# Attention prologue and the hand-over to the feed-forward phase: splitting the first xT across two engines, and moving the final wait for the context stores

A Trainium2 kernel in raw Bass, reviewed for correctness before it was run.

## The reference

~~~python
import numpy as np
import jax
import jax.numpy as jnp
def _softmax(x, axis=-1):
    return jax.nn.softmax(x, axis=axis)
def _gelu(x):
    return jax.nn.gelu(x, approximate=True)
def _silu(x):
    return jax.nn.silu(x)
def _sigmoid(x):
    return jax.nn.sigmoid(x)
def _layernorm(x, axis=-1, eps=1e-05):
    m = jnp.mean(x, axis=axis, keepdims=True)
    v = jnp.var(x, axis=axis, keepdims=True)
    return (x - m) / jnp.sqrt(v + eps)
def _scatter_add(tgt, idx, src, axis=0):
    return tgt.at[idx].add(src)
def _segment_sum(src, seg, n):
    return jax.ops.segment_sum(src, seg, n)
kernel_name = 'mk_adj_resnorm_d1_adj_r2_423bc6'
def setup_inputs(seed: int=0):
    np.random.seed(seed)
    _w = jnp.asarray
    def _rec_inputs():
        import jax
        import jax.numpy as jnp
        _gk = jax.random.key(seed)
        x = -0.0001538 + 1 * jax.random.normal(jax.random.fold_in(_gk, 1), (16, 512, 384), jnp.float32)
        _a = jax.random.bernoulli(jax.random.fold_in(_gk, 2), 0.0078125, (16, 512, 512))
        _a = jnp.logical_or(_a, jnp.swapaxes(_a, -1, -2))
        _a = jnp.logical_or(_a, jnp.eye(512, dtype=bool))
        _af = _a.astype(jnp.float32)
        _af = _af * jax.random.uniform(jax.random.fold_in(_gk, 3), (16, 512, 512), jnp.float32, 0.05, 5.06092)
        adj = _af
        return (x, adj)
    x, adj = _rec_inputs()
    def _L0_gnn_setup():
        import jax, jax.numpy as jnp
        import numpy as np
        D_MODEL = 384
        NHEADS = 8
        D_FF = 1536
        B, N = (8, 512)
        EPS = 1e-06
        def _rmsnorm(x, alpha, gamma):
            x = x * jax.lax.rsqrt(jnp.mean(x * x, axis=-1, keepdims=True) + EPS)
            return alpha * x + gamma
        key = jax.random.key(seed)
        ks = jax.random.split(key, 10)
        d, f = (D_MODEL, D_FF)
        s = 1.0 / np.sqrt(d)
        inp = {'x': jax.random.normal(ks[0], (B, N, d), dtype=jnp.float32), 'attn_bias': jax.random.normal(ks[1], (B, N, N), dtype=jnp.float32), 'wq': jax.random.normal(ks[2], (d, d), dtype=jnp.float32) * s, 'bq': jnp.zeros((d,), jnp.float32), 'wk': jax.random.normal(ks[3], (d, d), dtype=jnp.float32) * s, 'bk': jnp.zeros((d,), jnp.float32), 'wv': jax.random.normal(ks[4], (d, d), dtype=jnp.float32) * s, 'bv': jnp.zeros((d,), jnp.float32), 'wo': jax.random.normal(ks[5], (d, d), dtype=jnp.float32) * s, 'bo': jnp.zeros((d,), jnp.float32), 'w1': jax.random.normal(ks[6], (d, f), dtype=jnp.float32) * s, 'b1': jnp.zeros((f,), jnp.float32), 'w2': jax.random.normal(ks[7], (f, d), dtype=jnp.float32) * (1.0 / np.sqrt(f)), 'b2': jnp.zeros((d,), jnp.float32), 'alpha1': jnp.ones((d,), jnp.float32), 'gamma1': jnp.ones((d,), jnp.float32), 'alpha2': jnp.ones((d,), jnp.float32), 'gamma2': jnp.ones((d,), jnp.float32)}
        return inp
    _L0_gnn_all = _L0_gnn_setup()
    _L0_gnn_in = {k: v for k, v in _L0_gnn_all.items() if k in ('wq', 'bq', 'wk', 'bk', 'wv', 'bv', 'wo', 'bo', 'w1', 'b1', 'w2', 'b2', 'alpha1', 'gamma1', 'alpha2', 'gamma2')}
    del _L0_gnn_all
    return {'x': x, 'adj': adj, 'L0_gnn_wq': _L0_gnn_in['wq'], 'L0_gnn_bq': _L0_gnn_in['bq'], 'L0_gnn_wk': _L0_gnn_in['wk'], 'L0_gnn_bk': _L0_gnn_in['bk'], 'L0_gnn_wv': _L0_gnn_in['wv'], 'L0_gnn_bv': _L0_gnn_in['bv'], 'L0_gnn_wo': _L0_gnn_in['wo'], 'L0_gnn_bo': _L0_gnn_in['bo'], 'L0_gnn_w1': _L0_gnn_in['w1'], 'L0_gnn_b1': _L0_gnn_in['b1'], 'L0_gnn_w2': _L0_gnn_in['w2'], 'L0_gnn_b2': _L0_gnn_in['b2'], 'L0_gnn_alpha1': _L0_gnn_in['alpha1'], 'L0_gnn_gamma1': _L0_gnn_in['gamma1'], 'L0_gnn_alpha2': _L0_gnn_in['alpha2'], 'L0_gnn_gamma2': _L0_gnn_in['gamma2']}
def reference(x, adj, L0_gnn_wq, L0_gnn_bq, L0_gnn_wk, L0_gnn_bk, L0_gnn_wv, L0_gnn_bv, L0_gnn_wo, L0_gnn_bo, L0_gnn_w1, L0_gnn_b1, L0_gnn_w2, L0_gnn_b2, L0_gnn_alpha1, L0_gnn_gamma1, L0_gnn_alpha2, L0_gnn_gamma2):
    import jax
    import jax.numpy as jnp
    def _L0_gnn_ref(x, attn_bias, wq, bq, wk, bk, wv, bv, wo, bo, w1, b1, w2, b2, alpha1, gamma1, alpha2, gamma2):
        import jax, jax.numpy as jnp
        import numpy as np
        D_MODEL = 384
        NHEADS = 8
        D_FF = 1536
        B, N = (8, 512)
        EPS = 1e-06
        def _rmsnorm(x, alpha, gamma):
            x = x * jax.lax.rsqrt(jnp.mean(x * x, axis=-1, keepdims=True) + EPS)
            return alpha * x + gamma
        b, n, d = x.shape
        h = NHEADS
        dh = d // h
        scaling = dh ** (-0.5)
        def split_heads(t):
            return t.reshape(b, n, h, dh).transpose(0, 2, 1, 3)
        q = split_heads(x @ wq + bq)
        k = split_heads(x @ wk + bk)
        v = split_heads(x @ wv + bv)
        scores = jnp.einsum('bhqd,bhkd->bhqk', q, k) * scaling
        scores = scores + attn_bias[:, None, :, :]
        attn = jax.nn.softmax(scores, axis=-1)
        ctx = jnp.einsum('bhij,bhjd->bhid', attn, v)
        ctx = ctx.transpose(0, 2, 1, 3).reshape(b, n, d)
        attn_out = ctx @ wo + bo
        x = _rmsnorm(x + attn_out, alpha1, gamma1)
        ff = jax.nn.silu(x @ w1 + b1) @ w2 + b2
        x = _rmsnorm(x + ff, alpha2, gamma2)
        return x
    x = _layernorm(x + _L0_gnn_ref(x, adj, L0_gnn_wq, L0_gnn_bq, L0_gnn_wk, L0_gnn_bk, L0_gnn_wv, L0_gnn_bv, L0_gnn_wo, L0_gnn_bo, L0_gnn_w1, L0_gnn_b1, L0_gnn_w2, L0_gnn_b2, L0_gnn_alpha1, L0_gnn_gamma1, L0_gnn_alpha2, L0_gnn_gamma2), axis=-1)
    return x
_drawn_inputs = setup_inputs
def setup_inputs(seed=0):
    import zlib
    import numpy as np
    out = dict(_drawn_inputs(seed))
    spreads = {'L0_gnn_bq': (0.0, 0.8),
     'L0_gnn_bk': (0.0, 0.8),
     'L0_gnn_bv': (0.0, 0.1),
     'L0_gnn_bo': (0.0, 0.1),
     'L0_gnn_b1': (0.0, 0.34),
     'L0_gnn_b2': (0.0, 0.1),
     'L0_gnn_alpha1': (1.0, 0.2),
     'L0_gnn_gamma1': (1.0, 0.2),
     'L0_gnn_alpha2': (1.0, 0.2),
     'L0_gnn_gamma2': (1.0, 0.2)}
    factors = {}
    for name, (base, spread) in spreads.items():
        noise = np.random.default_rng([zlib.crc32(name.encode()), seed]).standard_normal(out[name].shape)
        drawn = base * np.exp(spread * noise) if base else spread * noise
        out[name] = jnp.asarray(drawn.astype(out[name].dtype))
    for name, factor in factors.items():
        out[name] = (out[name] * factor).astype(out[name].dtype)
    return out
~~~

## The kernel before

This version passed the check below.

Parts that the change does not touch are left out, as marked.

~~~python
from contextlib import ExitStack
import concourse.bass as bass
from concourse import mybir
FP32 = mybir.dt.float32
FP32R = mybir.dt.float32r
ALU = mybir.AluOpType
ACT = mybir.ActivationFunctionType
P = 128
B, N, D = 16, 512, 384
H = 8
DH = D // H
F = 1536
TT = N // P
KT = D // P
JT = F // P
LAST = B - 1
EPS_RMS = 1e-6
EPS_LN = 1e-5
BIG = 3.0e38
DMA = 16
def pieces_of_head(h):
    out, f, end = [], h * DH, (h + 1) * DH
# ... lines 23 to 30 left out
LO = 64
V_COLS = LO + DH
STACK_DMAS = [2 * len(heads_of_tile(t)) for t in range(KT)]
PAIRS = 2 * H
AHEAD = 3
SIDE = {0: ["k2"], 1: ["v0", "v1"], 2: ["v2", "v3"], 6: ["q0"], 8: ["k0"], 10: ["q1"], 12: ["k1"], 14: ["q2"]}
XT_AT = (2, 3, 4)
PROLOGUE_USES = ["q0", "k0", "q1", "k1", "q2"]
PARTS_HI = {"q": (0, 2), "k": (0,)}
PROJECTIONS = [f"{kind}{t}" for t in range(KT) for kind in "qk"]
SHARED_USES = [s for p in range(PAIRS) for s in ([f"pv{(p // 2 - 1) % H}"] if p % 2 else []) + SIDE.get(p, [])]
# ... lines 42 to 51 left out
    return (PROLOGUE_USES if prologue else SHARED_USES).index(step) % 2
def use_before(step, b):
    at = SHARED_USES.index(step)
    for s in SHARED_USES[at % 2:at:2][::-1]:
        if not left_out(s, b):
            return s, batch_of(s, b)
    if isinstance(b, int) and b == 0:
        return PROLOGUE_USES[at % 2::2][-1], 0
    s = [s for s in SHARED_USES[at % 2::2] if not left_out(s, b - 1)][-1]
    return s, batch_of(s, b - 1)
def steps_of(p, b, kinds):
    return [(s, s[:-1], int(s[-1])) for s in SIDE.get(p, []) if s[:-1] in kinds and not left_out(s, b)]
def pair_at(b, p):
    return b + p // PAIRS, p % PAIRS // 2, p % 2
def pairs_of(b, p):
    if isinstance(b, int) and not 0 <= b + p // PAIRS < B:
        return []
    return [pair_at(b, p)]
def wait_past(eng, sem, value):
    if isinstance(value, int) and value <= 0:
        return
    eng.wait_ge(sem, value)
def wait_apart(eng, sem, value, passed):
    if isinstance(value, int):
        wait_past(eng, sem, value)
    else:
        eng.compute_val(value)
        eng.wait_ge(passed, 1)
        eng.wait_ge(sem, value)
class Shared:
    def __init__(self, nc, stack):
        def sb(name, shape, dt=FP32):
            return stack.enter_context(nc.sbuf_tensor(name, shape, dt))
        self.wo_hi = sb("wo_hi", [P, KT, D], FP32R)
        self.wo_lo = sb("wo_lo", [P, KT, D], FP32R)
        self.ctx_a = sb("ctx_a", [P, KT, N])
        self.ctx_b = sb("ctx_b", [P, KT, N])
        self.ctx_loaded = stack.enter_context(nc.semaphore("ctx_loaded"))
        self.ctx_summed = stack.enter_context(nc.semaphore("ctx_summed"))
    def load_context(self, sp, ctx_dram, b):
        for part, buf in enumerate((self.ctx_a, self.ctx_b)):
            sp.dma_start(buf[:, :, :], ctx_dram[b, part].rearrange("(k p) n -> p k n", p=P))\
              .then_inc(self.ctx_loaded, DMA)
    def sum_context(self, pool, b):
        pool.wait_ge(self.ctx_loaded, 2 * DMA * (b + 1))
        for k in range(KT):
            pool.tensor_tensor(self.ctx_a[:, k, :], self.ctx_a[:, k, :], self.ctx_b[:, k, :], ALU.add)\
                .then_inc(self.ctx_summed, 1)
def attention_phase(nc, shared, xT, adj, wq, bqT, wk, bkT, wv, bv, wo, ctx_dram):
    ctx = ExitStack()
    with ctx:
        def sb(name, shape, dt=FP32):
            return ctx.enter_context(nc.sbuf_tensor(name, shape, dt))
        def pb(name, shape):
            return ctx.enter_context(nc.psum_tensor(name, shape, FP32))
        def sem(name):
            return ctx.enter_context(nc.semaphore(name))
        w_hi = {n: sb(f"w{n}_hi", [P, KT, D], FP32R) for n in "qkv"}
        w_lo = {n: sb(f"w{n}_lo", [P, KT, D], FP32R) for n in "qkv"}
        xT_raw = sb("xT_raw", [P, KT, N])
        xT_hi = sb("xT_hi", [P, KT, N], FP32R)
        xT_lo = sb("xT_lo", [P, KT, N], FP32R)
        stage = {"q": sb("stage_q", [P, 3, N], FP32R), "k": sb("stage_k", [P, 2, N], FP32R)}
        q_both = sb("q_both", [2 * DH, H, 2, N], FP32R)
        k_hl = sb("k_hl", [2 * DH, H, N], FP32R)
        v_s = sb("v_s", [P, TT, H, V_COLS], FP32R)
        adj_s = sb("adj_s", [P, TT, N])
        adj_first = sb("adj_first", [P, 2, N])
        probs = sb("probs", [P, 8, N])
        pT_hi = sb("pT_hi", [P, 2, TT, TT, P], FP32R)
        pT_lo = sb("pT_lo", [P, 2, TT, TT, P], FP32R)
        ctx_stage = sb("ctx_stage", [P, 2, N])
        bq_c = sb("bq_c", [P, KT])
        bk_c = sb("bk_c", [P, KT])
        bv_c = sb("bv_c", [P, H])
        ident = sb("ident", [P, P])
        row_max = sb("row_max", [P, 2 * TT])
        neg_max = sb("neg_max", [P, 2 * TT])
        row_sum = sb("row_sum", [P, 2 * TT])
        inv_sum = sb("inv_sum", [P, 2 * TT])
        ps_s = [pb(f"ps_s{i}", [P, N]) for i in range(2)]
        ps_t = [pb(f"ps_t{i}", [P, 2, N]) for i in range(2)]
        ps_g = [pb(f"ps_g{i}", [P, N]) for i in range(2)]
        w_loaded = {n: sem(f"w{n}_loaded") for n in "qkv"}
        consts_loaded = sem("consts_loaded")
        xT_loaded = sem("xT_loaded")
        adj_loaded = [sem(f"adj_loaded{i}") for i in range(2)]
        adj_first_loaded = sem("adj_first_loaded")
        zeroed = sem("zeroed")
        consts_ready = sem("consts_ready")
        w_step = sem("w_step")
        w_ready = {n: sem(f"w{n}_split") for n in "qkv"}
        xT_hi_done = sem("xT_hi_done")
        xT_split = sem("xT_split")
        proj_ready = sem("proj_ready")
        proj_hi = sem("proj_hi")
        proj_lo = sem("proj_lo")
        stacked = {n: [sem(f"{n}_stacked{t}") for t in range(KT)] for n in "qk"}
        v_ready = sem("v_ready")
        v_hi_done = sem("v_hi_done")
        v_lo_done = sem("v_lo_done")
        scores_ready = sem("scores_ready")
        logits_ready = sem("logits_ready")
        neg_max_ready = sem("neg_max_ready")
        exp_done = sem("exp_done")
        inv_done = sem("inv_done")
        probs_ready = [sem(f"probs_ready{i}") for i in range(2)]
        transposed = sem("transposed")
        pT_hi_done = sem("pT_hi_done")
        pT_lo_done = sem("pT_lo_done")
        pv_ready = sem("pv_ready")
        ctx_staged = sem("ctx_staged")
        ctx_stored = [sem(f"ctx_stored{i}") for i in range(2)]
        bq_scaled = sem("bq_scaled")
        wo_loaded = sem("wo_loaded")
        wo_hi_done = sem("wo_hi_done")
        wo_split = sem("wo_split")
        wo_raw = shared.ctx_a[:, :, 0:D]
        def score_no(b, h, qt):
            return H * TT * b + TT * h + qt + 1
        def ring(h, qt):
            return (TT * h + qt) % 8
        def pair_no(b, h, pair):
            return 2 * H * b + 2 * h + pair + 1
        def proj_at(kind, t):
            return PROJECTIONS.index(f"{kind}{t}")
        def proj_no(b, kind, t):
            return 2 * KT * b + proj_at(kind, t) + 1
        def proj_hi_no(b, kind, t, parts):
            return 3 * KT * b + sum(len(PARTS_HI[s[0]]) for s in PROJECTIONS[:proj_at(kind, t)]) + parts
        def context_at(b, p):
            return pairs_of(b, p - 2) if p % 2 else []
        block = ctx.enter_context(nc.Block())
        @block.sync
        def _(sp):
            def load_xT(b):
                sp.dma_start(xT_raw[:, :, :], xT[b].rearrange("(k p) n -> p k n", p=P)).then_inc(xT_loaded, DMA)
            def load_adj(tile, b, pair, loaded):
                rows = adj[b, 2 * pair * P:2 * (pair + 1) * P, :]
                sp.dma_start(tile, rows.rearrange("(t p) k -> p t k", p=P)).then_inc(loaded, DMA)
            def load_adj_pair(b, pair):
                wait_apart(sp, logits_ready, score_no(b - 1, H - 1, 2 * pair + 1), zeroed)
                load_adj(adj_s[:, 2 * pair:2 * pair + 2, :], b, pair, adj_loaded[pair])
            def stack_projection(b, kind, t, earlier):
                if not isinstance(earlier, int) or earlier >= 0:
                    wait_apart(sp, scores_ready, score_no(earlier, heads_of_tile(t)[-1], TT - 1), zeroed)
                wait_apart(sp, proj_lo, proj_no(b, kind, t), zeroed)
                sp.wait_ge(proj_hi, proj_hi_no(b, kind, t, len(PARTS_HI[kind])))
                for h in heads_of_tile(t):
                    for tile, src, dst, n in pieces_of_head(h):
# ... lines 202 to 210 left out
            def store_context(b, h):
                sp.wait_ge(ctx_staged, H * b + h + 1)
                for part, row in enumerate((0, LO)):
                    sp.dma_start(ctx_dram[b, part, h * DH:(h + 1) * DH, :],
                                 ctx_stage[row:row + DH, h % 2, :]).then_inc(ctx_stored[h % 2], DMA)
            def batch(b, last=False):
                for p in range(PAIRS):
                    if p == 0 and not last:
                        sp.wait_ge(xT_split, KT * (b + 1))
                        load_xT(b + 1)
                    if p == 1 and not last:
                        wait_apart(sp, logits_ready, score_no(b, 0, 1), zeroed)
                        load_adj(adj_first[:, :, :], b + 1, 0, adj_first_loaded)
                    if p == 1 and last:
                        sp.wait_ge(wo_split, 1)
                        for par in range(2):
                            sp.wait_ge(ctx_stored[par], 2 * DMA * H // 2)
                        shared.load_context(sp, ctx_dram, 0)
                    if p in (11, 12) and not last:
                        load_adj_pair(b + 1, p - 11)
                    for step, kind, t in steps_of(p - 1, b, "qk"):
                        of = batch_of(step, b)
                        stack_projection(of, kind, t, of - 1)
                    for of, h, _ in context_at(b, p):
                        store_context(of, h)
            wide = probs[:, :, :].rearrange("p a n -> p (a n)")
            for i, (n, w) in enumerate((("q", wq), ("k", wk), ("v", wv))):
                sp.dma_start(wide[:, i * KT * D:(i + 1) * KT * D].rearrange("p (k n) -> p k n", k=KT),
                             w.rearrange("(k p) n -> p k n", p=P)).then_inc(w_loaded[n], DMA)
                if n == "q":
                    load_xT(0)
                    sp.dma_start(bq_c[:, :], bqT).then_inc(consts_loaded, DMA)
                    sp.dma_start(bk_c[:, :], bkT).then_inc(consts_loaded, DMA)
            sp.wait_ge(zeroed, 1)
            sp.dma_start(bv_c[0:DH, :], bv).then_inc(consts_loaded, DMA)
            load_adj(adj_first[:, :, :], 0, 0, adj_first_loaded)
            load_adj(adj_s[:, 2:4, :], 0, 1, adj_loaded[1])
            load_adj(adj_s[:, 0:2, :], 0, 0, adj_loaded[0])
            sp.dma_start(wo_raw, wo.rearrange("(k p) d -> p k d", p=P)).then_inc(wo_loaded, DMA)
            for step in PROLOGUE_USES:
                stack_projection(0, step[0], int(step[1]), -1)
            batch(0)
            with sp.Fori(1, LAST) as b:
                batch(b)
            batch(LAST, last=True)
            store_context(LAST, H - 1)
            for par in range(2):
                sp.wait_ge(ctx_stored[par], 2 * DMA * B * H // 2)
        @block.gpsimd
        def _(pool):
            def xT_low(b, k):
                wait_apart(pool, xT_hi_done, KT * b + k + 1, consts_ready)
                pool.tensor_tensor(xT_lo[:, k, :], xT_raw[:, k, :], xT_hi[:, k, :].bitcast(FP32),
                                   ALU.subtract).then_inc(xT_split, 1)
            def normalise(b, h, pair):
                at = ring(h, 2 * pair + 1)
                wait_apart(pool, inv_done, pair_no(b, h, pair), consts_ready)
                pool.tensor_scalar(probs[:, at, :], probs[:, at, :], inv_sum[:, at:at + 1], None,
                                   ALU.mult).then_inc(probs_ready[1], 1)
            def batch(b, last=False):
                for p in range(PAIRS):
                    for pair in pairs_of(b, p + AHEAD - 1):
                        normalise(*pair)
                    if p in XT_AT and not last:
                        xT_low(b + 1, p - XT_AT[0])
                    if p == 6 and last:
                        shared.sum_context(pool, 0)
            pool.memset(bv_c[:, :], 0.0).then_inc(zeroed, 1)
            pool.memset(v_s[:, :, :, DH:LO].bitcast(FP32), 0.0).then_inc(consts_ready, 1)
            pool.memset(ident[:, :], 0.0).then_inc(consts_ready, 1)
            pool.wait_ge(consts_ready, 2)
            pool.affine_select(out=ident[:, :], in_=ident[:, :], compare_op=ALU.not_equal, fill=1.0,
                               base=0, pattern=[[-1, P]], channel_multiplier=1).then_inc(consts_ready, 1)
            for k in range(KT):
                xT_low(0, k)
            pool.wait_ge(wo_loaded, DMA)
            pool.tensor_copy(shared.wo_hi[:, :, :], wo_raw).then_inc(wo_hi_done, 1)
            pool.wait_ge(wo_hi_done, 1)
            pool.tensor_tensor(shared.wo_lo[:, :, :], wo_raw, shared.wo_hi[:, :, :].bitcast(FP32), ALU.subtract)\
                .then_inc(wo_split, 1)
            for p in range(AHEAD - 1):
                normalise(0, p // 2, p % 2)
            batch(0)
            with pool.Fori(1, LAST) as b:
                batch(b)
            batch(LAST, last=True)
        @block.scalar
        def _(act):
            def project_hi(b, kind, t, bank):
                act.wait_ge(proj_ready, proj_no(b, kind, t))
                if t > 0:
                    act.wait_ge(stacked[kind][t - 1], DMA * STACK_DMAS[t - 1] * (b + 1))
                else:
                    wait_past(act, stacked[kind][KT - 1], DMA * STACK_DMAS[KT - 1] * b)
                bias = bq_c if kind == "q" else bk_c
                nc.scalar.activation(stage[kind][:, 0, :], ps_g[bank][:, :], ACT.Identity,
                                     bias=bias[:, t:t + 1]).then_inc(proj_hi, 1)
                if kind == "q":
                    act.wait_ge(proj_hi, proj_hi_no(b, kind, t, 1))
                    nc.scalar.activation(stage[kind][:, 2, :], stage[kind][:, 0, :].bitcast(FP32), ACT.Copy)\
                      .then_inc(proj_hi, 1)
            def xT_high(b, k):
                act.wait_ge(xT_loaded, DMA * (b + 1))
                wait_past(act, v_ready, TT * b)
                nc.scalar.activation(xT_hi[:, k, :], xT_raw[:, k, :], ACT.Copy).then_inc(xT_hi_done, 1)
            def v_hi(b, kt):
                act.wait_ge(v_ready, TT * b + kt + 1)
                wait_past(act, pv_ready, H * b)
                nc.scalar.activation(v_s[:, kt, :, 0:DH],
                                     ps_g[shared_bank(f"v{kt}")][:, 0:D].rearrange("p (h d) -> p h d", h=H),
                                     ACT.Copy)\
                  .then_inc(v_hi_done, 1)
# ... lines 323 to 334 left out
            def stage_context(b, h):
                act.wait_ge(pv_ready, H * b + h + 1)
                wait_past(act, ctx_stored[h % 2], 2 * DMA * (H // 2 * b + h // 2))
                bank = shared_bank(f"pv{h}")
                nc.scalar.activation(ctx_stage[0:V_COLS, h % 2, :], ps_g[bank][0:V_COLS, :], ACT.Identity,
# ... lines 340 to 372 left out
            stage_context(LAST, H - 1)
        @block.vector
        def _(dve):
            def project_lo(b, kind, t, bank):
                dve.wait_ge(proj_hi, proj_hi_no(b, kind, t, 1))
                bias = bq_c if kind == "q" else bk_c
                nc.vector.scalar_tensor_tensor(out=stage[kind][:, 1, :], in0=ps_g[bank][:, :],
                                               scalar=bias[:, t:t + 1], in1=stage[kind][:, 0, :].bitcast(FP32),
                                               op0=ALU.add, op1=ALU.subtract).then_inc(proj_lo, 1)
            def v_lo(b, kt):
                dve.wait_ge(v_hi_done, TT * b + kt + 1)
                nc.vector.tensor_tensor(v_s[:, kt, :, LO:V_COLS],
                                        ps_g[shared_bank(f"v{kt}")][:, 0:D].rearrange("p (h d) -> p h d", h=H),
                                        v_s[:, kt, :, 0:DH].bitcast(FP32), ALU.subtract).then_inc(v_lo_done, 1)
            def logits(b, h, pair):
                for qt in (2 * pair, 2 * pair + 1):
# ... lines 389 to 395 left out
                    wait_apart(dve, transposed, pair_no(b, h, pair) - 4, consts_loaded)
                    nc.vector.tensor_tensor_reduce(out=probs[:, at, :], in0=ps_s[qt % 2][:, :],
                                                   in1=rows, scale=1.0, scalar=-BIG,
                                                   op0=ALU.add, op1=ALU.max,
                                                   accum_out=row_max[:, at:at + 1]).then_inc(logits_ready, 1)
            def negate_max(b, h, pair):
                at = ring(h, 2 * pair)
                dve.wait_ge(logits_ready, score_no(b, h, 2 * pair + 1))
                nc.vector.tensor_scalar(neg_max[:, at:at + 2], row_max[:, at:at + 2], -1.0, None, ALU.mult)\
                    .then_inc(neg_max_ready, 1)
            def invert_sum(b, h, pair):
                at = ring(h, 2 * pair)
                dve.wait_ge(exp_done, score_no(b, h, 2 * pair + 1))
                nc.vector.reciprocal(inv_sum[:, at:at + 2], row_sum[:, at:at + 2]).then_inc(inv_done, 1)
            def normalise(b, h, pair):
                at = ring(h, 2 * pair)
                dve.wait_ge(inv_done, pair_no(b, h, pair))
                nc.vector.tensor_scalar(probs[:, at, :], probs[:, at, :], inv_sum[:, at:at + 1], None,
                                        ALU.mult).then_inc(probs_ready[0], 1)
            def pT_low(b, h, pair):
                dve.wait_ge(pT_hi_done, pair_no(b, h, pair))
                s = slice(2 * pair, 2 * pair + 2)
                nc.vector.tensor_tensor(pT_lo[:, h % 2, s, :, :].rearrange("p q k i -> p (q k i)"),
                                        ps_t[pair][:, :, :].rearrange("p q n -> p (q n)"),
                                        pT_hi[:, h % 2, s, :, :].rearrange("p q k i -> p (q k i)").bitcast(FP32),
                                        ALU.subtract).then_inc(pT_lo_done, 1)
            def batch(b, last=False):
                for p in range(PAIRS):
                    for ahead in pairs_of(b, p + AHEAD):
                        logits(*ahead)
                    for pair in pairs_of(b, p + AHEAD - 1):
                        invert_sum(*pair)
                    for ahead in pairs_of(b, p + AHEAD):
                        negate_max(*ahead)
                    for step, kind, t in steps_of(p - 1, b, "qk"):
                        project_lo(batch_of(step, b), kind, t, shared_bank(step))
                    pT_low(b, p // 2, p % 2)
                    for pair in pairs_of(b, p + AHEAD - 1):
                        normalise(*pair)
                    for _, _, kt in steps_of(p, b, "v"):
                        v_lo(b, kt)
            wide = probs[:, :, :].rearrange("p a n -> p (a n)")
            steps = 0
            for i, n in enumerate("qkv"):
                w_raw = wide[:, i * KT * D:(i + 1) * KT * D]
                dve.wait_ge(w_loaded[n], DMA)
                if n == "q":
                    nc.vector.tensor_scalar(w_raw, w_raw, DH ** -0.5, None, ALU.mult).then_inc(w_step, 1)
                    steps += 1
                    dve.wait_ge(w_step, steps)
                hi, lo = (w[n][:, :, :].rearrange("p k n -> p (k n)") for w in (w_hi, w_lo))
                nc.vector.tensor_copy(hi, w_raw).then_inc(w_step, 1)
                steps += 1
                dve.wait_ge(w_step, steps)
                nc.vector.tensor_tensor(lo, w_raw, hi.bitcast(FP32), ALU.subtract).then_inc(w_ready[n], 1)
                if n == "k":
                    dve.wait_ge(consts_loaded, 3 * DMA)
                    nc.vector.tensor_scalar(bq_c[:, :], bq_c[:, :], DH ** -0.5, None, ALU.mult)\
                        .then_inc(bq_scaled, 1)
            dve.wait_ge(bq_scaled, 1)
            dve.wait_ge(w_ready["v"], 1)
            def prologue_lo(step):
                project_lo(0, step[0], int(step[1]), shared_bank(step, prologue=True))
            for step in PROLOGUE_USES[:-1]:
                prologue_lo(step)
            for p in range(AHEAD):
                logits(0, p // 2, p % 2)
                negate_max(0, p // 2, p % 2)
            prologue_lo(PROLOGUE_USES[-1])
            for p in range(AHEAD - 1):
                invert_sum(0, p // 2, p % 2)
                normalise(0, p // 2, p % 2)
            batch(0)
            with dve.Fori(1, LAST) as b:
                batch(b)
            batch(LAST, last=True)
        @block.tensor
        def _(pe):
            def wait_for_bank(step, b):
                user, of = use_before(step, b)
                kind, no = user[:-1], int(user[-1])
                if kind == "v":
                    pe.wait_ge(v_lo_done, TT * of + no + 1)
                elif kind == "pv":
                    pe.wait_ge(ctx_staged, H * of + no + 1)
                else:
                    pe.wait_ge(proj_lo, proj_no(of, kind, no))
            def three_passes(out, pairs, done):
                n = 0
                for (a_hi, a_lo), (b_hi, b_lo) in pairs:
                    for lhsT, rhs in ((a_hi, b_hi), (a_hi, b_lo), (a_lo, b_hi)):
                        last = nc.tensor.matmul(out, lhsT=lhsT, rhs=rhs, start=(n == 0),
                                                stop=(n == 3 * len(pairs) - 1))
                        n += 1
                last.then_inc(done, 1)
            def project(b, kind, t, bank):
                cols = slice(t * P, (t + 1) * P)
                three_passes(ps_g[bank][:, :],
                             [((w_hi[kind][:, k, cols], w_lo[kind][:, k, cols]),
                               (xT_hi[:, k, :], xT_lo[:, k, :])) for k in range(KT)], proj_ready)
            def project_v(b, kt):
                toks = slice(kt * P, (kt + 1) * P)
                three_passes(ps_g[shared_bank(f"v{kt}")][:, 0:D],
                             [((xT_hi[:, k, toks], xT_lo[:, k, toks]),
                               (w_hi["v"][:, k, :], w_lo["v"][:, k, :])) for k in range(KT)], v_ready)
            def scores(b, h, qt):
# ... lines 502 to 532 left out
            def batch(b, last=False):
                for p in range(PAIRS):
# ... lines 535 to 541 left out
                    for step, kind, t in steps_of(p, b, ("v", "q", "k")):
# ... lines 543 to 545 left out
                        else:
                            of = batch_of(step, b)
                            if t == 0 and kind == "q":
                                pe.wait_ge(xT_split, KT * (of + 1))
                            project(of, kind, t, shared_bank(step))
            pe.wait_ge(consts_ready, 3)
            pe.wait_ge(xT_split, KT)
            def prologue_project(i):
                step = PROLOGUE_USES[i]
# ... lines 555 to 571 left out
def feed_forward_phase(nc, shared, x, ctx_dram, bo, w1, b1T, w2, b2, alpha1, gamma1, alpha2, gamma2, out):
    ctx = ExitStack()
    with ctx:
        def sb(name, shape, dt=FP32):
            return ctx.enter_context(nc.sbuf_tensor(name, shape, dt))
        def pb(name, shape):
            return ctx.enter_context(nc.psum_tensor(name, shape, FP32))
        def sem(name):
            return ctx.enter_context(nc.semaphore(name))
        BUFS = 3
        wo_hi, wo_lo, ctx_a = shared.wo_hi, shared.wo_lo, shared.ctx_a
        w1_hi = sb("w1_hi", [P, KT, F], FP32R)
        w1_lo = sb("w1_lo", [P, KT, F], FP32R)
# ... lines 585 to 620 left out
        consts_ready = sem("consts2_ready")
        ctx_summed = shared.ctx_summed
        ctx_hi_done = sem("ctx_hi_done")
        ctx_split = sem("ctx_split")
# ... lines 625 to 659 left out
        JC = JT // 3
        CHUNKS = []
# ... lines 662 to 667 left out
        CHUNK_BEFORE = {3: 0, 4: 1, 5: 4}
        CHUNK_AT = {2: 3, 5: 4, 8: 5}
        CTX_AT = {3: 0, 4: 1, 5: 2}
        WO_AT = {8: 0, 9: 1, 10: 2, 11: 3}
        block = ctx.enter_context(nc.Block())
        @block.sync
        def _(sp):
# ... lines 675 to 683 left out
            def load_z_rows(b):
                sp.dma_start(z[:, :, :], rows(x[b])).then_inc(z_rows_loaded, DMA)
            def load_x1_rows(b):
                sp.dma_start(x1[:, :, :], rows(x[b])).then_inc(x1_rows_loaded, DMA)
            def store(b, t):
                sp.wait_ge(out_ready, TT * b + t + 1)
                sp.dma_start(out[b, t * P:(t + 1) * P, :], z[:, t, :]).then_inc(out_stored, DMA)
            def batch(b, first=False, last=False):
                if not last:
                    sp.wait_ge(ctx_split, KT * (b + 1))
                    shared.load_context(sp, ctx_dram, b + 1)
                if not first:
                    for t in (TT - 2, TT - 1):
                        store(b - 1, t)
                    wait_apart(sp, out_stored, DMA * TT * b, consts_loaded)
                    load_z_rows(b)
                if not last:
                    wait_apart(sp, xb2_ready, TT * (b + 1), consts_loaded)
                    wait_apart(sp, x1_transposed, KT * (b + 1), consts_loaded)
                    load_x1_rows(b + 1)
                if first:
                    load_chunk(5)
                    sp.wait_ge(chunk_lo, 6)
                    load_z_rows(b)
                for t in (0, 1):
                    store(b, t)
            load_x1_rows(0)
            load_chunk(0)
            for tile, vector in ((bo_b, bo), (alpha1_b, alpha1), (gamma1_b, gamma1)):
                sp.dma_start(tile[:, :], vector.partition_broadcast(P)).then_inc(first_consts_loaded, DMA)
            load_chunk(1)
            load_chunk(2)
            sp.dma_start(b1_c[:, :], b1T).then_inc(consts_loaded, DMA)
            for tile, vector in ((b2_b, b2), (alpha2_b, alpha2), (gamma2_b, gamma2)):
                sp.dma_start(tile[:, :], vector.partition_broadcast(P)).then_inc(consts_loaded, DMA)
            load_chunk(3)
            load_chunk(4)
            batch(0, first=True)
            with sp.Fori(1, LAST) as b:
                batch(b)
            batch(LAST, last=True)
            for t in (TT - 2, TT - 1):
                store(LAST, t)
            sp.wait_ge(out_stored, DMA * TT * B)
        @block.gpsimd
        def _(pool):
            def power(n, b, t, squared, mean_ready, done):
                wait_apart(pool, squared, TT * b + t + 1, consts_ready)
                pool.tensor_scalar(mean_sq[n][:, t:t + 1], sum_sq[n][:, t:t + 1], 1.0 / D, EPS_RMS,
                                   ALU.mult, ALU.add).then_inc(mean_ready, 1)
                pool.wait_ge(mean_ready, TT * b + t + 1)
                pool.tensor_tensor(rms[n][:, t:t + 1], mean_sq[n][:, t:t + 1], minus_half[:, t:t + 1], ALU.pow)\
                    .then_inc(done, 1)
            def inverse_std(b, t):
                wait_apart(pool, aggregated, TT * b + t + 1, consts_ready)
                pool.tensor_scalar(var_eps[:, t:t + 1], mean_var[:, t, 1:2], EPS_LN, None, ALU.add)\
                    .then_inc(var_ready, 1)
                pool.wait_ge(var_ready, TT * b + t + 1)
                pool.tensor_tensor(inv_std[:, t:t + 1], var_eps[:, t:t + 1], minus_half[:, t:t + 1], ALU.pow)\
                    .then_inc(inv_std_ready, 1)
            def add_bo(b):
                pool.wait_ge(x1_rows_loaded, DMA * (b + 1))
                for t in range(TT):
                    pool.tensor_tensor(x1[:, t, :], x1[:, t, :], bo_b[:, :], ALU.add).then_inc(xbo_ready, 1)
            def first_norm(b):
                def add_gamma(t):
                    pool.wait_ge(scaled1, TT * b + t + 1)
                    pool.tensor_tensor(x1[:, t, :], x1[:, t, :], gamma1_b[:, :], ALU.add).then_inc(x1_ready, 1)
                for t in range(TT):
                    power(0, b, t, squared1, mean1_ready, rms1_ready)
                    if t > 0:
                        add_gamma(t - 1)
                add_gamma(TT - 1)
            def batch(b, first=False, last=False):
                if not first:
                    inverse_std(b - 1, TT - 1)
                if not last:
                    shared.sum_context(pool, b + 1)
                if first:
                    pool.wait_ge(chunk_lo, W1_CHUNKS + 1)
# ... lines 764 to 793 left out
        def _(act):
# ... lines 795 to 843 left out
            batch(LAST, last=True)
        @block.vector
        def _(dve):
            def split_chunk(i):
                buf, _, hi, lo = CHUNKS[i]
                dve.wait_ge(chunk_hi, i + 1)
                nc.vector.tensor_tensor(lo, buf, hi.bitcast(FP32), ALU.subtract).then_inc(chunk_lo, 1)
            def context_low(b, k):
                dve.wait_ge(ctx_hi_done, KT * b + k + 1)
                nc.vector.tensor_tensor(ctx_lo[:, k, :], ctx_a[:, k, :], ctx_hi[:, k, :].bitcast(FP32),
                                        ALU.subtract).then_inc(ctx_split, 1)
            def first_residual(b, t):
                dve.wait_ge(wo_ready, TT * b + t + 1)
                dve.wait_ge(xbo_ready, TT * b + t + 1)
                nc.vector.tensor_tensor(x1[:, t, :], ps_x[t % 2][:, 0:D], x1[:, t, :], ALU.add)\
                    .then_inc(resid1_ready, 1)
            def first_scale(b, t):
                dve.wait_ge(rms1_ready, TT * b + t + 1)
                nc.vector.scalar_tensor_tensor(out=x1[:, t, :], in0=x1[:, t, :], scalar=rms[0][:, t:t + 1],
                                               in1=alpha1_b[:, :], op0=ALU.mult, op1=ALU.mult)\
                    .then_inc(scaled1, 1)
            def x1T_low(b, k):
                dve.wait_ge(x1T_hi_done, KT * b + k + 1)
                nc.vector.tensor_tensor(x1T_lo[:, k, :], ps_x[k][:, :], x1T_hi[:, k, :].bitcast(FP32),
                                        ALU.subtract).then_inc(x1T_lo_done, 1)
            def second_residual(b, t):
                dve.wait_ge(down_ready, TT * b + t + 1)
                dve.wait_ge(xb2_ready, TT * b + t + 1)
                nc.vector.tensor_tensor(y[:, t, :], ps_y[t % 2][:, 0:D], y[:, t, :], ALU.add)\
                    .then_inc(resid2_ready, 1)
            def second_norm(b, t):
                dve.wait_ge(rms2_ready, TT * b + t + 1)
                nc.vector.scalar_tensor_tensor(out=y[:, t, :], in0=y[:, t, :], scalar=rms[1][:, t:t + 1],
                                               in1=alpha2_b[:, :], op0=ALU.mult, op1=ALU.mult)\
                    .then_inc(scaled2, 1)
                dve.wait_ge(xg_ready, TT * b + t + 1)
                dve.wait_ge(scaled2, TT * b + t + 1)
                nc.vector.tensor_tensor(z[:, t, :], y[:, t, :], z[:, t, :], ALU.add).then_inc(summed, 1)
                dve.wait_ge(summed, TT * b + t + 1)
                nc.vector.bn_stats(stats[:, t, :], z[:, t, :]).then_inc(stats_done, 1)
                wait_apart(dve, stats_done, TT * b + t + 1, consts_loaded)
                nc.vector.bn_aggr(mean_var[:, t, :], stats[:, t, :]).then_inc(aggregated, 1)
            def finish(b, t):
                dve.wait_ge(inv_std_ready, TT * b + t + 1)
                nc.vector.tensor_scalar(z[:, t, :], z[:, t, :], mean_var[:, t, 0:1], inv_std[:, t:t + 1],
                                        ALU.subtract, ALU.mult).then_inc(out_ready, 1)
            def batch(b, first=False, last=False):
                for j in range(JT):
                    if j == 0:
                        wait_past(dve, down_ready, TT * b)
                    dve.wait_ge(hidden_ready, JT * b + j + 1)
                    nc.vector.tensor_copy(h_hi[:, j, :], hidden[:, j % BUFS, :]).then_inc(h_hi_done, 1)
                    dve.wait_ge(h_hi_done, JT * b + j + 1)
                    nc.vector.tensor_tensor(h_lo[:, j, :], hidden[:, j % BUFS, :], h_hi[:, j, :].bitcast(FP32),
                                            ALU.subtract).then_inc(h_lo_done, 1)
                    if first and j in CHUNK_AT:
                        split_chunk(CHUNK_AT[j])
# ... lines 901 to 1011 left out
def transformer_layer(nc, x, xT, adj, wq, bqT, wk, bkT, wv, bv, wo, bo, w1, b1T, w2, b2,
                      alpha1, gamma1, alpha2, gamma2, out):
    ctx_dram = nc.dram_tensor("ctx_dram", (B, 2, D, N), FP32, kind="Internal").ap()
    with ExitStack() as stack:
        shared = Shared(nc, stack)
        attention_phase(nc, shared, xT, adj, wq, bqT, wk, bkT, wv, bv, wo, ctx_dram)
        feed_forward_phase(nc, shared, x, ctx_dram, bo, w1, b1T, w2, b2, alpha1, gamma1, alpha2, gamma2, out)
def kernel(x, adj, **layer):
    import numpy as _np
# ... lines 1021 to 1035 left out
    for name, a in ins:
        arrays[f"in_{name}"] = _np.ascontiguousarray(a)
        args.append(nc.dram_tensor(f"in_{name}", a.shape, mybir.dt.from_np(a.dtype), kind="ExternalInput").ap())
    args.append(nc.dram_tensor("out_0", (B, N, D), FP32, kind="ExternalOutput").ap())
# ... lines 1040 to 1043 left out
~~~

## The change

The change shortens the kernel's start and the seam between its two phases. Two of batch 0's three xT low parts move from GpSimd to the Vector engine, right after the q weight split, so that the first projections can begin sooner. The context-store semaphores move into `Shared`. The Sync engine can then leave the attention phase without waiting for the last stores, issue the feed-forward loads, and wait for the stores just before its batch loop, ahead of any further context load.

~~~diff
--- before.py
+++ after.py
@@ -85,8 +85,9 @@
         self.wo_hi = sb("wo_hi", [P, KT, D], FP32R)
         self.wo_lo = sb("wo_lo", [P, KT, D], FP32R)
         self.ctx_a = sb("ctx_a", [P, KT, N])
         self.ctx_b = sb("ctx_b", [P, KT, N])
+        self.ctx_stored = [stack.enter_context(nc.semaphore(f"ctx_stored{i}")) for i in range(2)]
         self.ctx_loaded = stack.enter_context(nc.semaphore("ctx_loaded"))
         self.ctx_summed = stack.enter_context(nc.semaphore("ctx_summed"))
     def load_context(self, sp, ctx_dram, b):
         for part, buf in enumerate((self.ctx_a, self.ctx_b)):
@@ -160,9 +161,9 @@
         pT_hi_done = sem("pT_hi_done")
         pT_lo_done = sem("pT_lo_done")
         pv_ready = sem("pv_ready")
         ctx_staged = sem("ctx_staged")
-        ctx_stored = [sem(f"ctx_stored{i}") for i in range(2)]
+        ctx_stored = shared.ctx_stored
         bq_scaled = sem("bq_scaled")
         wo_loaded = sem("wo_loaded")
         wo_hi_done = sem("wo_hi_done")
         wo_split = sem("wo_split")
@@ -253,10 +254,8 @@
             with sp.Fori(1, LAST) as b:
                 batch(b)
             batch(LAST, last=True)
             store_context(LAST, H - 1)
-            for par in range(2):
-                sp.wait_ge(ctx_stored[par], 2 * DMA * B * H // 2)
         @block.gpsimd
         def _(pool):
             def xT_low(b, k):
                 wait_apart(pool, xT_hi_done, KT * b + k + 1, consts_ready)
@@ -280,10 +279,9 @@
             pool.memset(ident[:, :], 0.0).then_inc(consts_ready, 1)
             pool.wait_ge(consts_ready, 2)
             pool.affine_select(out=ident[:, :], in_=ident[:, :], compare_op=ALU.not_equal, fill=1.0,
                                base=0, pattern=[[-1, P]], channel_multiplier=1).then_inc(consts_ready, 1)
-            for k in range(KT):
-                xT_low(0, k)
+            xT_low(0, 0)
             pool.wait_ge(wo_loaded, DMA)
             pool.tensor_copy(shared.wo_hi[:, :, :], wo_raw).then_inc(wo_hi_done, 1)
             pool.wait_ge(wo_hi_done, 1)
             pool.tensor_tensor(shared.wo_lo[:, :, :], wo_raw, shared.wo_hi[:, :, :].bitcast(FP32), ALU.subtract)\
@@ -447,8 +445,13 @@
                 nc.vector.tensor_copy(hi, w_raw).then_inc(w_step, 1)
                 steps += 1
                 dve.wait_ge(w_step, steps)
                 nc.vector.tensor_tensor(lo, w_raw, hi.bitcast(FP32), ALU.subtract).then_inc(w_ready[n], 1)
+                if n == "q":
+                    for k in range(1, KT):
+                        dve.wait_ge(xT_hi_done, k + 1)
+                        nc.vector.tensor_tensor(xT_lo[:, k, :], xT_raw[:, k, :], xT_hi[:, k, :].bitcast(FP32),
+                                                ALU.subtract).then_inc(xT_split, 1)
                 if n == "k":
                     dve.wait_ge(consts_loaded, 3 * DMA)
                     nc.vector.tensor_scalar(bq_c[:, :], bq_c[:, :], DH ** -0.5, None, ALU.mult)\
                         .then_inc(bq_scaled, 1)
@@ -717,8 +720,10 @@
             for tile, vector in ((b2_b, b2), (alpha2_b, alpha2), (gamma2_b, gamma2)):
                 sp.dma_start(tile[:, :], vector.partition_broadcast(P)).then_inc(consts_loaded, DMA)
             load_chunk(3)
             load_chunk(4)
+            for stored in shared.ctx_stored:
+                sp.wait_ge(stored, 2 * DMA * B * H // 2)
             batch(0, first=True)
             with sp.Fori(1, LAST) as b:
                 batch(b)
             batch(LAST, last=True)
~~~

## The check

The check is the build for the chip, then a run in the instruction-level simulator with its race detector on. The run must end, and the outputs must be finite and agree with the reference within bounds. The ways it can end:

A. it passes
B. a data race: two accesses to the same memory (SBUF, PSUM or DRAM) that nothing orders, a PSUM bank conflict among them
C. a semaphore race: a wait that different increments can meet, or an increment or clear that is not ordered with a wait and can change what the wait sees
D. deadlock or hang: instructions wait on each other for ever, whether the build finds the cycle, the simulator stops, or the run times out
E. NaN or inf turns up in an output or on the way
F. wrong values: finite, but they differ from the reference by more than the check allows
G. a read of memory that was never written or still holds another tile's data, or an access out of bounds
H. the build refuses the kernel: no space, an operand or instruction that the hardware rules do not allow, or a check of the builder such as low-precision accumulation
I. the chip stops the program with an error

## The review, before the run

**xT split, batch 0.** GpSimd writes `xT_lo[:, 0, :]` and the Vector engine writes slices 1 and 2. The regions are disjoint. The Vector engine waits `xT_hi_done` at 2 and 3, and ScalarE increments it in order.

`xT_split` now has two producers, 1 + 2 = 3 increments. Both first-batch waits (`pe.wait_ge(xT_split, KT)` and SP's `KT * (b + 1)`) need 3, so no subset can meet them.

The fourth increment is GpSimd's `xT_low(1, 0)`. It needs `xT_hi_done` at 4, hence `xT_loaded` at 32, hence SP past `xT_split >= 3`. It also needs `v_ready >= 4`, hence PE past its own wait. No increment overtakes a wait.

**Reuse of the xT buffers.** `load_xT(1)` overwrites `xT_raw` only after all three low parts. ScalarE rewrites `xT_hi` after `v_ready`, and GpSimd rewrites `xT_lo` after that. Both are ordered behind the Vector engine's accesses.

**Deadlock.** The Vector engine now waits for `xT_hi_done` before it produces `bq_scaled`. This hangs only if ScalarE waits for `bq_scaled` before `xT_high(0, ·)`. That prologue is not shown. ScalarE needs the bias only in `project_hi`, so the bad order is unlikely.

**Dtypes.** The Vector subtract into FP32R has the same form as the weight split. Both SBUF inputs start at partition 0.

**Store counts.** Each parity gets 16 batches × 4 heads × 2 DMAs × 16 = 2048, which equals `2 * DMA * B * H // 2`. The semaphores live in `Shared`, so they are not released between phases. `load_context` for batch 1 comes after the moved wait, so `ctx_dram` is safe. Batch 0's context was already waited for in the last attention batch.

**SBUF across the phase boundary (least trusted).** The removed wait also protected `ctx_stage`, which the store DMAs read. It is allocated in the attention `ExitStack` and released when that phase ends. No other attention wait covers the last two stores. `stage_context(LAST, 7)` waits only for head 5, the previous user of its slot. Heads 6 and 7 can therefore still be reading slots 0 and 1. A block boundary can order the engines, but it does not replace the completion semaphore of these Sync DMAs; the Trainium skill's page "DMA: Bandwidth & Descriptors" says that only the full 16 means that all data has landed.

Offsets per partition after `Shared`, assuming allocation in order:
- Attention: `w_hi`/`w_lo` 27648, three xT buffers 18432, stages 10240, `q_both` 32768, `k_hl` 16384, `v_s` 14336, `adj_s` + `adj_first` 12288, `probs` 16384, `pT_hi` + `pT_lo` 32768. `ctx_stage` occupies 181248 to 185344.
- Feed-forward: four weight tiles 73728, `ctx_hi`/`ctx_lo` 12288, `x1` 6144, `x1T_hi`/`x1T_lo` 12288, `hidden` 6144, `h_hi`/`h_lo` 49152, `y` and `z` 12288, six broadcast vectors 9216. That is 181248 already, using shapes inferred from their uses.

The remaining tiles (`b1_c`, probably an identity, `minus_half`, `squares`, `sum_sq`, `mean_sq`, `rms`, `stats` and so on) add roughly 2400 bytes. Whatever the order, the top of the feed-forward allocation lies on slot 0 of `ctx_stage` and reaches into slot 1.

Few of those tiles could be safe there. The statistics of the second norm follow `load_chunk(5)` and `load_z_rows`, which come after the moved wait. They total about 200 bytes.

Constants, the first-norm tiles and the early DMAs have no such edge. `b1_c` is loaded by SP before the wait. The constants behind `consts_ready` and batch 0's first-norm scratch are written by engines that do not wait for the final `ctx_stored` counts. Head 6's DMA reads partitions 0–47 and 64–111, which 128-partition tiles cover. This is an unordered DMA read against a later write.

In simulated time head 6's store has probably landed, so values would likely be right. A detector that follows synchronisation should still report it. The main doubts are the unseen allocation list and how the detector treats DMA reads across the boundary.

Numerics are otherwise unchanged.

Chances: A 0.28, B 0.58, C 0.05, D 0.04, E 0.01, F 0.01, G 0.01, H 0.01, I 0.01.

Forecast: B

## The result

The version read memory that it had not written, or went out of bounds.

~~~text
RuntimeError: Attempt to read data for sbuf tensor ctx_stage (id: 29) accessed memory that's potentially conflicting with
  - ident2 (line 579, 
~~~

## The repair

A later version passed the same check. Against the failing version:

~~~diff
--- before.py
+++ after.py
@@ -80,19 +80,18 @@
         eng.wait_ge(sem, value)
 class Shared:
     def __init__(self, nc, stack):
         def sb(name, shape, dt=FP32):
             return stack.enter_context(nc.sbuf_tensor(name, shape, dt))
         self.wo_hi = sb("wo_hi", [P, KT, D], FP32R)
         self.wo_lo = sb("wo_lo", [P, KT, D], FP32R)
         self.ctx_a = sb("ctx_a", [P, KT, N])
         self.ctx_b = sb("ctx_b", [P, KT, N])
-        self.ctx_stored = [stack.enter_context(nc.semaphore(f"ctx_stored{i}")) for i in range(2)]
         self.ctx_loaded = stack.enter_context(nc.semaphore("ctx_loaded"))
         self.ctx_summed = stack.enter_context(nc.semaphore("ctx_summed"))
     def load_context(self, sp, ctx_dram, b):
         for part, buf in enumerate((self.ctx_a, self.ctx_b)):
             sp.dma_start(buf[:, :, :], ctx_dram[b, part].rearrange("(k p) n -> p k n", p=P))\
               .then_inc(self.ctx_loaded, DMA)
     def sum_context(self, pool, b):
         pool.wait_ge(self.ctx_loaded, 2 * DMA * (b + 1))
         for k in range(KT):
@@ -156,19 +155,19 @@
         neg_max_ready = sem("neg_max_ready")
         exp_done = sem("exp_done")
         inv_done = sem("inv_done")
         probs_ready = [sem(f"probs_ready{i}") for i in range(2)]
         transposed = sem("transposed")
         pT_hi_done = sem("pT_hi_done")
         pT_lo_done = sem("pT_lo_done")
         pv_ready = sem("pv_ready")
         ctx_staged = sem("ctx_staged")
-        ctx_stored = shared.ctx_stored
+        ctx_stored = [sem(f"ctx_stored{i}") for i in range(2)]
         bq_scaled = sem("bq_scaled")
         wo_loaded = sem("wo_loaded")
         wo_hi_done = sem("wo_hi_done")
         wo_split = sem("wo_split")
         wo_raw = shared.ctx_a[:, :, 0:D]
         def score_no(b, h, qt):
             return H * TT * b + TT * h + qt + 1
         def ring(h, qt):
             return (TT * h + qt) % 8
@@ -249,18 +248,20 @@
             load_adj(adj_s[:, 0:2, :], 0, 0, adj_loaded[0])
             sp.dma_start(wo_raw, wo.rearrange("(k p) d -> p k d", p=P)).then_inc(wo_loaded, DMA)
             for step in PROLOGUE_USES:
                 stack_projection(0, step[0], int(step[1]), -1)
             batch(0)
             with sp.Fori(1, LAST) as b:
                 batch(b)
             batch(LAST, last=True)
             store_context(LAST, H - 1)
+            for par in range(2):
+                sp.wait_ge(ctx_stored[par], 2 * DMA * B * H // 2)
         @block.gpsimd
         def _(pool):
             def xT_low(b, k):
                 wait_apart(pool, xT_hi_done, KT * b + k + 1, consts_ready)
                 pool.tensor_tensor(xT_lo[:, k, :], xT_raw[:, k, :], xT_hi[:, k, :].bitcast(FP32),
                                    ALU.subtract).then_inc(xT_split, 1)
             def normalise(b, h, pair):
                 at = ring(h, 2 * pair + 1)
                 wait_apart(pool, inv_done, pair_no(b, h, pair), consts_ready)
@@ -715,20 +716,18 @@
             for tile, vector in ((bo_b, bo), (alpha1_b, alpha1), (gamma1_b, gamma1)):
                 sp.dma_start(tile[:, :], vector.partition_broadcast(P)).then_inc(first_consts_loaded, DMA)
             load_chunk(1)
             load_chunk(2)
             sp.dma_start(b1_c[:, :], b1T).then_inc(consts_loaded, DMA)
             for tile, vector in ((b2_b, b2), (alpha2_b, alpha2), (gamma2_b, gamma2)):
                 sp.dma_start(tile[:, :], vector.partition_broadcast(P)).then_inc(consts_loaded, DMA)
             load_chunk(3)
             load_chunk(4)
-            for stored in shared.ctx_stored:
-                sp.wait_ge(stored, 2 * DMA * B * H // 2)
             batch(0, first=True)
             with sp.Fori(1, LAST) as b:
                 batch(b)
             batch(LAST, last=True)
             for t in (TT - 2, TT - 1):
                 store(LAST, t)
             sp.wait_ge(out_stored, DMA * TT * B)
         @block.gpsimd
         def _(pool):
~~~

## Which parts matter

Each of these was run through the same check:

- only the part of the repair at lines 165 to 165 (from `ctx_stored = shared.ctx_stored`) of the failing version: was refused by the build ("AssertionError: semaphore name "ctx_stored0" already allocated /   line 1045, in kernel: transformer_layer(nc, *args) /   line 1022, in transformer_layer: attention_phase(nc, shared, xT, adj, wq, bqT, wk, bkT, wv, bv, wo, ctx_dram)")
- only the part of the repair at lines 258 to 258 (from `@block.gpsimd`) of the failing version: passed the check
- only the part of the repair at lines 724 to 725 (from `for stored in shared.ctx_stored:`) of the failing version: read memory that it had not written, or went out of bounds, as before

## Why

The fault is the removal of the last two lines of Sync's attention program:

`for par in range(2):`
`    sp.wait_ge(ctx_stored[par], 2 * DMA * B * H // 2)`

Those waits looked like protection for `ctx_dram` only. They also guarded the source of the stores. `ctx_stage` is allocated through the attention phase's `sb` helper, so it belongs to that phase's `ExitStack`. Its bytes are free for the feed-forward phase once the stack closes.

The events in the failing version are as follows; the third happens when the kernel is built, the others when it runs.

1. ScalarE stages the last head with `stage_context(LAST, H - 1)`. Sync's `sp.wait_ge(ctx_staged, H * b + h + 1)` then asks for 8·15 + 7 + 1 = 128. That says the data is in `ctx_stage`, not that any DMA has read it.
2. Sync issues the two DMAs of head 7 and reaches the end of its program. Head 6's stores have no later completion wait in the attention phase either. `stage_context(LAST, 7)` uses slot 1 and waits only for its previous user, head 5.
3. While the kernel is being built, `attention_phase` returns and its stack is released. `feed_forward_phase` allocates its own tensors over the same bytes. The message names `ident2 (line 579`. Counting the diff, the feed-forward `sb` helper's `return` moves from line 576 to 579, so `ident2` is a tensor of the second phase.
4. The only new wait on the stores is on Sync, after `load_chunk(4)`: `sp.wait_ge(stored, 2 * DMA * B * H // 2)`, which is 2048 per parity. That delays Sync's `batch(0, first=True)`. It does not hold back work on the other engines that needs nothing Sync issues after it, and the bytes of `ctx_stage` were handed on at build time whatever it does.
5. A read of `ctx_stage` then touches bytes that `ident2` has written, and the simulator refuses it. The only readers of `ctx_stage` in the printed code are the store DMAs in `store_context`.

The runs of parts decide the repair. Restoring only the wait at the end of Sync's attention program (line 258) passes. Every store has then completed before that program ends, so Sync leaves the attention phase with no read of `ctx_stage` in flight. This cures the fault in the check, because the missing order is put back.

Removing only the wait at lines 724 to 725 fails as before, so that wait is neither the cause nor a cure. Restoring only the local `ctx_stored` at line 165 is refused by the build. `Shared` still holds `ctx_stored0`, so the name clashes, and the refusal says nothing about the fault. Moving the semaphores into `Shared` is harmless, since the passing part keeps it.

The xT split between GpSimd and the Vector engine is untouched by the repair and has nothing to do with the fault.

The message is cut off. It does not settle whether head 6 or head 7 was being read, or which engine wrote `ident2`.

## On a chip

The missing order is real on a chip too: the DMA page of the Trainium skill treats only the full completion count as proof that a transfer is done, and the code lets the second phase reuse `ctx_stage` without it. A store that reads after `ident2` is written would put foreign bytes into the last batch's context in `ctx_dram`. Whether the timing on silicon would let that happen is not run.

## The review in hindsight

The review named the cause but chose another letter. It said that the removed wait "also protected `ctx_stage`", that the buffer is released with the attention `ExitStack`, and that heads 6 and 7 could still be reading. It even guessed that an identity was among the tiles placed on top.

The step that went wrong was the one from the cause to the letter. After "In simulated time head 6's store has probably landed, so values would likely be right" it left only the race detector to object, although G covers a read of bytes that hold another tile's data. G got 0.01. Whether head 6's store had in fact landed, the cut-off message does not say. Head 7's DMAs are the last thing Sync issues before leaving the phase, with no completion wait behind them. A late read of reused bytes was therefore possible by the code. The simulator checks whose data the bytes hold when they are read, and that check spoke first.

The placing on slot 0 and the start of slot 1, "Whatever the order", is neither confirmed nor refuted by the message. It rested on inferred shapes and an assumed allocation order, as the review itself said, and the message does not say which slot was hit.

## What to carry to other kernels

When a final DMA wait is moved past the end of a scope, list both ends of the DMA: the destination that later code reads, and the source buffer that the scope releases. Keeping the semaphore alive in a longer-lived object does not keep the buffer alive. A wait placed on one engine in the next phase protects only what that engine does afterwards and what other engines do behind a semaphore wait that leads back to it. Check that every engine or DMA that can write the reused bytes is ordered behind the completion count; the passing part puts the wait back at the end of Sync's program in the first phase. Moving the source buffer out of the scope as well was not run.
